# A change to a kernel

A Trainium2 kernel in Tile. Each change is traced through the code before it is run; then its result is given, and at the end why.

## The inputs

From the reference program:

~~~python
kernel_name = 'mk_xattn_ffn_d2_seqx_r4_b32a1e'
~~~

The reference program's inputs, by name, type and shape:

~~~text
x: float32 [32, 128, 256]
ctx_1024: float32 [32, 128, 256]
mask_BxSxS2_ik1: int32 [32, 128, 128]
L0_ffn_w_gate: float32 [768, 256]
L0_ffn_w_up: float32 [768, 256]
L0_ffn_w_down: float32 [256, 768]
L1_xattn_Wq: float32 [256, 1024]
L1_xattn_bq: float32 [1024]
L1_xattn_Wk: float32 [256, 1024]
L1_xattn_bk: float32 [1024]
L1_xattn_Wv: float32 [256, 1024]
L1_xattn_bv: float32 [1024]
L1_xattn_Wo: float32 [1024, 256]
L1_xattn_bo: float32 [256]
L1_xattn_ln_gamma: float32 [256]
L1_xattn_ln_beta: float32 [256]
L1_ffn_W1: float32 [8, 256, 1024]
L1_ffn_b1: float32 [8, 1024]
L1_ffn_W2: float32 [8, 1024, 256]
L1_ffn_b2: float32 [8, 256]
L1_ffn_Wr: float32 [256, 8]
L1_ffn_br: float32 [8]
~~~

## The kernel

This version passes the check below. Parts that the changes do not touch are left out, as marked.

~~~python
from contextlib import ExitStack
import concourse.bass as bass
import concourse.tile as tile
from concourse import bass_isa, mybir
from concourse.masks import make_identity
from concourse._compat import with_exitstack
F32 = mybir.dt.float32
I32 = mybir.dt.int32
U32 = mybir.dt.uint32
I16 = mybir.dt.int16
U16 = mybir.dt.uint16
AF = mybir.ActivationFunctionType
ALU = mybir.AluOpType
AX = mybir.AxisListType
PSUM = bass.MemoryType.PSUM
DRAM = bass.MemoryType.DRAM
P = 128
# ... lines 18 to 21 left out
def bc(ap, axis, n):
    u = ap.unsqueeze(axis)
    shape = list(u.shape)
    shape[axis] = n
    return u.to_broadcast(shape)
@with_exitstack
def tile_xattn_ffn_d2(
# ... lines 29 to 43 left out
    bo,
    gamma,
    beta,
    w1b,
    w2,
    b2,
    wr,
    br,
    out,
):
    nc = tc.nc
    B, S, D = x.shape
    KD = D // P
    H0 = 16
    HD0 = D // H0
    I0 = w_gate.shape[0]
    M0 = I0 // P
    HD1 = 64
    D1 = H0 * HD1
    M1 = D1 // P
    E = b2.shape[0]
    FF = 1024
    MF = FF // P
    NB = (B * S - E) // P + E
# ... lines 68 to 75 stand in the diff
    make_identity(nc, ident)
    neghalf = const.tile([P, 4], F32, name="neghalf")
    nc.gpsimd.memset(neghalf, -0.5)
    kacc = const.tile([E, D], F32, name="kacc")
    def ln_stats(tiles, n, tag):
        mv = small.tile([P, n, 2], F32, tag=f"mv{tag}", name=f"mv{tag}")
        for i, t in enumerate(tiles):
            st = small.tile([P, 6], F32, tag=f"st{tag}", name=f"st{tag}")
            nc.vector.bn_stats(st, t)
            nc.vector.bn_aggr(mv[:, i, :], st)
        ve = small.tile([P, n], F32, tag=f"ve{tag}", name=f"ve{tag}")
        nc.vector.tensor_scalar_add(ve, mv[:, :, 1], EPS)
        rstd = small.tile([P, n], F32, tag=f"rs{tag}", name=f"rs{tag}")
        nc.gpsimd.tensor_tensor(rstd, ve, neghalf[:, :n], ALU.pow)
        return mv, rstd
    def ln_apply(dst, src, mv, rstd, i):
        nc.vector.tensor_scalar(
            dst, src, mv[:, i, 0:1], rstd[:, i : i + 1], ALU.subtract, ALU.mult
        )
    def global_absmax(parts, name):
        m = const.tile([P, 1], F32, name=f"m_{name}")
        nc.vector.tensor_reduce(m, parts, AX.X, ALU.max)
        g = const.tile([P, 1], F32, name=f"g_{name}")
        nc.gpsimd.partition_all_reduce(g, m, P, bass_isa.ReduceOp.max)
        return g
    def scale_of(g, factor, name):
        s = const.tile([P, 1], F32, name=f"s_{name}")
        nc.vector.tensor_scalar(s, g, factor / QMAX, TINY, ALU.mult, ALU.max)
# ... lines 104 to 106 left out
    xqp = tc.tile_pool(name="xqp", bufs=1, side="right")
    xqT = xqp.__enter__().tile([P, KD, B * P], F32, name="xqT")
    wpool = tc.tile_pool(name="w0", bufs=1, side="left")
    wp = wpool.__enter__()
    wuT = wp.tile([P, KD, I0], F32, name="wuT")
    wgT = wp.tile([P, KD, I0], F32, name="wgT")
    wdT = wp.tile([P, M0, D], F32, name="wdT")
    with (
        tc.tile_pool(name="xn1p", bufs=1, side="left") as xnp,
        tc.tile_pool(name="aload", bufs=2, side="left") as ld,
        tc.tile_pool(name="awork", bufs=2, side="left") as wk_,
        tc.tile_pool(name="a_sc", bufs=2, space=PSUM) as psc,
        tc.tile_pool(name="a_pt", bufs=2, space=PSUM) as ppt,
        tc.tile_pool(name="a_o", bufs=1, space=PSUM) as po,
        tc.tile_pool(name="a_tr", bufs=1, space=PSUM) as ptr,
    ):
        xn1 = xnp.tile([P, B, D], F32, name="xn1")
        amax_x = xnp.tile([P, B], F32, name="amax_x")
# ... lines 125 to 127 left out
        nc.gpsimd.affine_select(
            out=bmask, in_=bmask, pattern=[[-HD0, hpc]], compare_op=ALU.is_ge,
            fill=0.0, base=0, channel_multiplier=1,
        )
        nc.gpsimd.affine_select(
            out=bmask, in_=bmask, pattern=[[HD0, hpc]], compare_op=ALU.is_ge,
            fill=0.0, base=HD0 - 1, channel_multiplier=-1,
        )
        other = xnp.tile([P, E, E], F32, name="other")
        nc.gpsimd.memset(other, 1.0)
        nc.gpsimd.affine_select(
            out=other, in_=other, pattern=[[1, E], [-1, E]], compare_op=ALU.not_equal,
            fill=0.0, base=0, channel_multiplier=0,
        )
        ones8 = xnp.tile([E, E], F32, name="ones8")
        nc.gpsimd.memset(ones8, 1.0)
        groups = B // 4
        def load(g):
# ... lines 146 to 149 left out
            mg = ld.tile([P, 4, P], I32, tag="mg", name="mg")
# ... lines 151 to 153 left out
        def lpbq(w, dst, name):
            no, ni = w.shape
# ... lines 156 to 159 left out
            sc = small.tile([P, a * nb], F32, tag="wsc", name=f"wsc_{name}")
            nc.vector.tensor_reduce(sc, flat, AX.X, ALU.max, apply_absolute_value=True)
            nc.vector.tensor_scalar(sc, sc, 1.0 / 7.0, TINY, ALU.mult, ALU.max)
            inv = small.tile([P, a * nb], F32, tag="winv", name=f"winv_{name}")
            nc.vector.reciprocal(inv, sc)
            wi = ld.tile([P, a * nb, 32], I16, tag="wi", name=f"wi_{name}")
            nc.vector.tensor_tensor(wi, flat, bc(inv, 2, 32), ALU.mult)
            nc.vector.tensor_scalar(wi, wi, 7.0, -8.0, ALU.min, ALU.max)
            nc.vector.tensor_tensor(flat, wi, bc(sc, 2, 32), ALU.mult)
            for k in range(ni // P):
                for a0 in range(0, a, 4):
                    n = min(4, a - a0)
                    ps = ppt.tile([P, 4, P], F32, tag="pt", name="ps_w")
                    for i in range(n):
                        nc.tensor.transpose(
                            ps[:, i, :], wt[:, a0 + i, k * P : (k + 1) * P], ident
                        )
                    nc.scalar.copy(
                        dst[:, k, a0 * P : (a0 + n) * P],
# ... lines 179 to 183 left out
        b2s = xnp.tile([E, D], F32, name="b2s")
        nc.scalar.dma_start(out=b2s, in_=b2)
        rb1 = xnp.tile([P, E, MF], F32, name="rb1")
        nc.scalar.dma_start(
            out=rb1, in_=w1b.rearrange("(e p) f -> p e f", p=P)[:, :, KD * FF :]
        )
        nc.vector.tensor_scalar_max(rb1, rb1, 0.0)
        ps_k = po.tile([P, 512], F32, tag="o", name="ps_b2")
        nc.tensor.matmul(ps_k[:E, :D], lhsT=ones8, rhs=b2s, start=True, stop=True)
        nc.vector.tensor_copy(kacc, ps_k[:E, :D])
        def unrouted(e):
            w2e = ld.tile([P, MF, D], F32, tag="w2e", name="w2e", bufs=1)
            nc.scalar.dma_start(
                out=w2e, in_=w2[e * P : (e + 1) * P, :].rearrange("p (c d) -> p c d", d=D)
            )
            lt = wk_.tile([P, MF, E], F32, tag="lt", name="lt")
            nc.vector.tensor_tensor(
                lt, bc(rb1[:, e, :], 2, E), bc(other[:, e, :], 1, MF), ALU.mult
            )
            ps = ptr.tile([P, 512], F32, tag="tr", name="ps_r")
            for c in range(MF):
                nc.tensor.matmul(
                    ps[:E, :D], lhsT=lt[:, c, :], rhs=w2e[:, c, :],
# ... lines 207 to 212 stand in the diff
            if i == 0:
                xg, cg, mg = loaded.pop(g)
                if g + 1 < groups:
                    loaded[g + 1] = load(g + 1)
                mneg = wk_.tile([P, 4, P], F32, tag="mneg", name="mneg")
                nc.gpsimd.tensor_scalar_mul(mneg, mg, -10000.0)
                mv, rstd = ln_stats([xg[:, n, :] for n in range(4)], 4, "a")
                grp.update(xg=xg, cg=cg, mneg=mneg, mv=mv, rstd=rstd)
            xg, cg = grp["xg"], grp["cg"]
            xn = wk_.tile([P, D], F32, tag="xn", name="xn")
            ln_apply(xn, xg[:, i, :], grp["mv"], grp["rstd"], i)
            tr = ptr.tile([P, 4, P], F32, tag="tr", name="tr")
            for k in range(KD):
                nc.tensor.transpose(tr[:, k, :], xn[:, k * P : (k + 1) * P], ident)
                nc.tensor.transpose(tr[:, 2 + k, :], cg[:, i, k * P : (k + 1) * P], ident)
            qkT = wk_.tile([P, 4, P], F32, tag="qkT", name="qkT")
            nc.vector.tensor_copy(qkT, tr)
            kblk = wk_.tile([P, KD, hpc, P], F32, tag="kblk", name="kblk")
            for k in range(KD):
                nc.gpsimd.tensor_tensor(
                    kblk[:, k], bc(qkT[:, 2 + k, :], 1, hpc), bc(bmask, 2, P), ALU.mult
                )
            sums = small.tile([P, H0], F32, tag="sums", name="sums")
# ... lines 236 to 239 left out
        def scores(s, k):
# ... lines 241 to 246 left out
            sc = wk_.tile([P, hpc, P], F32, tag="sc", name="sc")
            nc.vector.tensor_tensor(sc, sc_ps, bc(s["mneg"], 1, hpc), ALU.add)
            nmax = small.tile([P, hpc], F32, tag="nmax", name="nmax")
            nc.vector.tensor_reduce(nmax, sc, AX.X, ALU.max, negate=True)
            pr = wk_.tile([P, hpc, P], F32, tag="pr", name="pr")
            for h in range(hpc):
                hh = k * hpc + h
                nc.scalar.activation(
                    pr[:, h, :], sc[:, h, :], AF.Exp, bias=nmax[:, h : h + 1],
# ... lines 256 to 258 left out
        def values(s, k):
            pr = s["pr"].pop(k)
            prT = wk_.tile([P, hpc, P], F32, tag="prT", name="prT")
            for j in range(0, hpc, 4):
                pt = ppt.tile([P, 4, P], F32, tag="pt", name="pt")
                for h in range(4):
                    nc.tensor.transpose(pt[:, h, :], pr[:, j + h, :], ident)
# ... lines 266 to 269 left out
            if k == 0:
                s["o"] = po.tile([P, 512], F32, tag="o", name="o_ps")
# ... lines 272 to 277 left out
        def finish(s, b):
            rsum = small.tile([P, H0], F32, tag="rsum", name="rsum")
            nc.vector.reciprocal(rsum, s["sums"])
            x1 = wk_.tile([P, D], F32, tag="x1", name="x1")
            nc.vector.tensor_tensor(
                x1.rearrange("p (h d) -> p h d", d=HD0),
                s["o"][:, :D].rearrange("p (h d) -> p h d", d=HD0),
                bc(rsum, 2, HD0), ALU.mult,
            )
            nc.gpsimd.tensor_tensor(x1, x1, s["x"], ALU.add)
            nc.sync.dma_start(out=x1_d[b], in_=x1)
            mv1, rstd1 = ln_stats([x1], 1, "b")
            ln_apply(xn1[:, b, :], x1, mv1, rstd1, 0)
            nc.vector.tensor_reduce(
                amax_x[:, b : b + 1], xn1[:, b, :], AX.X, ALU.max,
# ... lines 293 to 297 left out
        for b in range(B):
            for k in range(KD):
                if k == 0 and b + 1 < B:
                    states[b + 1] = pre(b + 1)
                nb, nk = divmod(b * KD + k + 1, KD)
                if nb < B:
                    scores(states[nb], nk)
                values(states[b], k)
            finish(states.pop(b), b)
            if b % 4 == 3 and b // 4 < E:
                unrouted(b // 4)
        s_x, i_x = scale_of(global_absmax(amax_x, "x"), 1.0, "x")
        for b in range(B):
            q16 = wk_.tile([P, D], I16, tag="q16", name="q16")
            nc.vector.tensor_scalar_mul(q16, xn1[:, b, :], i_x)
            xq = wk_.tile([P, D], F32, tag="xq", name="xq")
            nc.scalar.activation(xq, q16, AF.Copy, scale=s_x)
            pt = ppt.tile([P, 4, P], F32, tag="pt", name="pt_x")
            for k in range(KD):
                nc.tensor.transpose(pt[:, k, :], xq[:, k * P : (k + 1) * P], ident)
            nc.vector.tensor_copy(xqT[:, :, b * P : (b + 1) * P], pt[:, :KD, :])
    TB = 512
    NT = B * P // TB
    with (
        tc.tile_pool(name="u16p", bufs=1, side="left") as up,
        tc.tile_pool(name="r1p", bufs=NT, side="left") as rp,
        tc.tile_pool(name="b_mm", bufs=4, space=PSUM) as pmm,
        tc.tile_pool(name="b_dn", bufs=3, space=PSUM) as pdn,
    ):
# ... lines 327 to 330 left out
        def absmax(n, t, r):
            for i in range(2):
                nc.vector.tensor_reduce(
                    amax[n][:, t, i : i + 1], r[:, i * HM : (i + 1) * HM, :], AX.XY,
                    ALU.max, apply_absolute_value=True,
                )
        def project(wT, n):
            tiles = []
            for t in range(NT):
                r = rp.tile([P, M0, TB], F32, tag="r1", name="r1")
                for m in range(M0):
                    ps = pmm.tile([P, TB], F32, tag="mm", name="ps_mm")
                    for k in range(KD):
                        nc.tensor.matmul(
                            ps, lhsT=wT[:, k, m * P : (m + 1) * P],
                            rhs=xqT[:, k, t * TB : (t + 1) * TB],
                            start=(k == 0), stop=(k == KD - 1),
# ... lines 348 to 350 left out
                tiles.append(r)
# ... lines 352 to 357 left out
        for t in range(NT):
            u = up.tile([P, M0, TB], I16, tag=f"u16_{t}", name=f"u16_{t}")
            nc.vector.tensor_scalar_mul(u, ups[t], i_u)
            u16.append(u)
# ... lines 362 to 364 left out
        with tc.tile_pool(name="bel", bufs=2, side="right") as el:
            for t in range(NT):
                for i in range(2):
# ... lines 368 to 374 left out
                    nc.vector.scalar_tensor_tensor(r, g16, s_g, s16, ALU.mult, ALU.mult)
# ... lines 376 to 379 left out
            for t in range(NT):
                for i in range(2):
# ... lines 382 to 384 left out
                    nc.vector.scalar_tensor_tensor(
                        r, g16, s_s, u16[t][:, i * HM : (i + 1) * HM, :], ALU.mult, ALU.mult
# ... lines 387 to 389 left out
        nc.vector.tensor_tensor(
            g_o, global_absmax(flat(amax["o"]), "o"), s_u, ALU.mult
        )
        s_o, i_o = scale_of(g_o, 1.0, "o")
        k_o = const.tile([P, 1], F32, name="k_o")
        nc.vector.tensor_tensor(k_o, i_o, s_u, ALU.mult)
        with tc.tile_pool(name="bdn", bufs=2, side="right") as dn:
            for t in range(NT):
                for i in range(2):
                    cols = slice(i * 256, (i + 1) * 256)
                    b0 = t * 4 + i * 2
                    x1 = dn.tile([P, 2, D], F32, tag="x1", name="x1r")
                    nc.sync.dma_start(out=x1, in_=x1_d[b0 : b0 + 2].rearrange("b s d -> s b d"))
                    o16 = dn.tile([P, M0, 256], I16, tag="o16", name="o16")
                    nc.vector.tensor_scalar_mul(o16, gates[t][:, :, cols], k_o)
                    oq = dn.tile([P, M0, 256], F32, tag="oq", name="oq")
                    nc.scalar.activation(oq, o16, AF.Copy, scale=s_o)
                    x2 = dn.tile([P, 2, D], F32, tag="x2", name="x2")
                    ps = pdn.tile([P, 2, D], F32, tag="dn", name="ps_dn")
                    for j in range(2):
                        for m in range(M0):
                            nc.tensor.matmul(
                                ps[:, j, :], lhsT=oq[:, m, j * P : (j + 1) * P],
                                rhs=wdT[:, m, :], start=(m == 0), stop=(m == M0 - 1),
                            )
                    nc.vector.tensor_tensor(x2, ps, x1, ALU.add)
# ... lines 416 to 423 stand in the diff
    nc.vector.tensor_copy(iota, iota_i)
    with (
        tc.tile_pool(name="cw", bufs=1, side="left") as cw,
        tc.tile_pool(name="cqkv", bufs=2, side="left") as qkv,
        tc.tile_pool(name="cld", bufs=2, side="left") as ld,
        tc.tile_pool(name="cwork", bufs=2, side="left") as wk_,
        tc.tile_pool(name="c_mm", bufs=2, space=PSUM) as pmm,
        tc.tile_pool(name="c_sc", bufs=2, space=PSUM) as psc,
        tc.tile_pool(name="c_pt", bufs=2, space=PSUM) as ppt,
        tc.tile_pool(name="c_o", bufs=2, space=PSUM) as po,
    ):
        wq_s = cw.tile([P, KD, D1], F32, name="wq_s")
        wk_s = cw.tile([P, KD, D1], F32, name="wk_s")
        wv_s = cw.tile([P, KD, D1], F32, name="wv_s")
        for t_, w_ in ((wq_s, wq), (wk_s, wk), (wv_s, wv)):
            nc.scalar.dma_start(out=t_, in_=w_.rearrange("(k p) n -> p k n", p=P))
        wo_s = cw.tile([P, M1, D], F32, name="wo_s")
        nc.scalar.dma_start(out=wo_s, in_=wo.rearrange("(m p) d -> p m d", p=P))
        wr_s = cw.tile([P, KD, E], F32, name="wr_s")
        nc.scalar.dma_start(out=wr_s, in_=wr.rearrange("(k p) e -> p k e", p=P))
        bqk = cw.tile([P, 2, M1], F32, name="bqk")
        with nc.allow_non_contiguous_dma(reason="biases by partition, 4 KB each"):
            nc.scalar.dma_start(out=bqk[:, 0, :], in_=bq.rearrange("(m p) -> p m", p=P))
            nc.scalar.dma_start(out=bqk[:, 1, :], in_=bk.rearrange("(m p) -> p m", p=P))
        rows = {}
# ... lines 449 to 454 stand in the diff
            b0 = g * G
            x2 = ld.tile([P, G, D], F32, tag="x2", name="x2c")
            nc.sync.dma_start(out=x2, in_=x2_d[b0 : b0 + G].rearrange("b s d -> s b d"))
            cg = ld.tile([P, G, D], F32, tag="cg", name="cgc")
            nc.sync.dma_start(out=cg, in_=cx[b0 : b0 + G].rearrange("b s d -> s b d"))
            return x2, cg
        def project_c(g, x2, cg, s):
            r = wk_.tile([P, G, D], F32, tag="r", name="r")
            mv, rstd = ln_stats([x2[:, i, :] for i in range(G)], G, "c")
            for i in range(G):
                ln_apply(r[:, i, :], x2[:, i, :], mv, rstd, i)
            rb = wk_.tile([P, G, D], F32, tag="rb", name="rb")
            nc.gpsimd.tensor_tensor(rb, r, bc(rows["bo"], 1, G), ALU.add)
            rT = wk_.tile([P, KD, TG], F32, tag="rT", name="rT")
            cT = wk_.tile([P, KD, TG], F32, tag="cT", name="cT")
            qT = qkv.tile([P, M1, TG], F32, tag="qT", name="qT")
            kT = qkv.tile([P, M1, TG], F32, tag="kT", name="kT")
            v = qkv.tile([P, G, D1], F32, tag="v", name="v")
            s.update(x2=x2, rb=rb, qT=qT, kT=kT, v=v)
            for src, dst in ((cg, cT), (r, rT)):
                pt = pmm.tile([P, KD, TG], F32, tag="mm", name="pt_c")
                for k in range(KD):
                    for i in range(G):
                        nc.tensor.transpose(
                            pt[:, k, i * P : (i + 1) * P],
                            src[:, i, k * P : (k + 1) * P], ident,
                        )
                nc.vector.tensor_copy(dst, pt)
            yield
            for m in range(M1):
                ps = pmm.tile([P, 2, TG], F32, tag="mm", name="ps_qk")
                for j, (w_, src) in enumerate(((wk_s, cT), (wq_s, rT))):
                    for k in range(KD):
                        nc.tensor.matmul(
                            ps[:, j, :], lhsT=w_[:, k, m * P : (m + 1) * P],
                            rhs=src[:, k, :], start=(k == 0), stop=(k == KD - 1),
                        )
                nc.scalar.activation(
                    kT[:, m, :], ps[:, 0, :], AF.Identity, bias=bqk[:, 1, m : m + 1]
                )
                nc.vector.tensor_scalar(
                    qT[:, m, :], ps[:, 1, :], bqk[:, 0, m : m + 1], HD1**-0.5,
                    ALU.add, ALU.mult,
                )
                yield
            for i in range(G):
                for n in range(0, D1, 512):
                    ps = pmm.tile([P, 512], F32, tag="mm", name="ps_v")
                    for k in range(KD):
                        nc.tensor.matmul(
                            ps, lhsT=cT[:, k, i * P : (i + 1) * P],
                            rhs=wv_s[:, k, n : n + 512],
                            start=(k == 0), stop=(k == KD - 1),
                        )
                    nc.vector.tensor_tensor(
                        v[:, i, n : n + 512], ps, rows["bv"][:, n : n + 512], ALU.add
                    )
                    yield
        def scores_c(s, i, hf, u):
            tok = slice(i * P, (i + 1) * P)
            pr = wk_.tile([P, 8, P], F32, tag="pr", name="pr_c")
            sums = small.tile([P, 8], F32, tag="sumsc", name="sumsc")
            u.update(pr=pr, sums=sums)
            for par in range(2):
# ... lines 519 to 526 left out
                nmax = small.tile([P, 4], F32, tag="nmaxc", name="nmaxc")
                nc.vector.tensor_reduce(nmax, sc, AX.X, ALU.max, negate=True)
                for mm in range(4):
                    h = 2 * mm + par
                    nc.scalar.activation(
                        pr[:, h, :], sc[:, mm, :], AF.Exp, bias=nmax[:, mm : mm + 1],
                        accum_out=sums[:, h : h + 1],
                    )
        def transpose_c(u):
            rsum = small.tile([P, 8], F32, tag="rsumc", name="rsumc")
            nc.vector.reciprocal(rsum, u["sums"])
            prT = wk_.tile([P, 8, P], F32, tag="prT", name="prT_c")
            u.update(rsum=rsum, prT=prT)
            for j in range(0, 8, 4):
                pt = ppt.tile([P, 4, P], F32, tag="pt", name="pt_p")
                for h in range(4):
                    nc.tensor.transpose(pt[:, h, :], u["pr"][:, j + h, :], ident)
# ... lines 544 to 547 left out
        def values_c(s, i, hf, u):
            o_ps = po.tile([P, 8, HD1], F32, tag="o", name="o_c")
# ... lines 550 to 554 left out
                )
            o_s = wk_.tile([P, 4, P], F32, tag="o_s", name="o_s")
            nc.vector.tensor_tensor(
                o_s.rearrange("p m (r d) -> p (m r) d", d=HD1), o_ps,
                bc(u["rsum"], 2, HD1), ALU.mult,
            )
            u["o_s"] = o_s
        def out_transpose_c(hf, u, oT):
            pt = ppt.tile([P, 4, P], F32, tag="pt", name="pt_o")
            for mm in range(4):
                nc.tensor.transpose(pt[:, mm, :], u["o_s"][:, mm, :], ident)
            nc.scalar.copy(oT[:, hf * 4 : hf * 4 + 4, :], pt)
        def finish_c(s, b, oT):
            i = b % G
            y_ps = po.tile([P, 512], F32, tag="o", name="y_ps")
            for m in range(M1):
                nc.tensor.matmul(
                    y_ps[:, :D], lhsT=oT[:, m, :], rhs=wo_s[:, m, :],
                    start=(m == 0), stop=(m == M1 - 1),
                )
            y = wk_.tile([P, D], F32, tag="y", name="y")
            nc.vector.tensor_tensor(y, y_ps[:, :D], s["rb"][:, i, :], ALU.add)
            mv1, rstd1 = ln_stats([y], 1, "d")
# ... lines 578 to 589 stand in the diff
                nc.tensor.transpose(pt[:, k, :], xn[:, k * P : (k + 1) * P], ident)
            xnT = wk_.tile([P, KD, P], F32, tag="xnT", name="xnT")
            nc.scalar.copy(xnT, pt[:, :KD, :])
            l_ps = po.tile([P, 512], F32, tag="o", name="l_ps")
            for k in range(KD):
                nc.tensor.matmul(
                    l_ps[:, :E], lhsT=xnT[:, k, :], rhs=wr_s[:, k, :],
                    start=(k == 0), stop=(k == KD - 1),
                )
            lg = small.tile([P, E], F32, tag="lg", name="lg")
            nc.vector.tensor_tensor(lg, l_ps[:, :E], rows["br"], ALU.add)
            top = small.tile([P, 8], F32, tag="top", name="top")
            nc.vector.max(top, lg)
            idx = small.tile([P, 8], U32, tag="idx", name="idx")
# ... lines 604 to 610 stand in the diff
        groups_ = {0: {}}
        for _ in project_c(0, *load_c(0), groups_[0]):
            pass
        ahead = load_c(1)
        units = {0: {}}
        scores_c(groups_[0], 0, 0, units[0])
        oTs, late, steps = {}, {}, iter(())
        for n in range(N):
            b, hf = divmod(n, 2)
            g, i = divmod(b, G)
            if i == 0 and hf == 0 and g + 1 < NG:
                groups_[g + 1] = {}
                steps = project_c(g + 1, *ahead, groups_[g + 1])
                if g + 2 < NG:
                    ahead = load_c(g + 2)
            if hf == 0:
                oTs[b] = wk_.tile([P, M1, P], F32, tag="oT", name="oT")
            transpose_c(units[n])
            if i == G - 1 and hf == 1:
                for _ in steps:
                    pass
            if n + 1 < N:
                nb, nhf = divmod(n + 1, 2)
                units[n + 1] = {}
                scores_c(groups_[nb // G], nb % G, nhf, units[n + 1])
            for _ in range(per):
                next(steps, None)
            values_c(groups_[g], i, hf, units[n])
            if n > 0:
                pb, phf = divmod(n - 1, 2)
# ... lines 641 to 812 stand in the diff
    "L1_xattn_Wq", "L1_xattn_bq", "L1_xattn_Wk", "L1_xattn_bk",
    "L1_xattn_Wv", "L1_xattn_bv", "L1_xattn_Wo", "L1_xattn_bo",
    "L1_xattn_ln_gamma", "L1_xattn_ln_beta",
    "W1b1", "W2", "L1_ffn_b2", "L1_ffn_Wr", "L1_ffn_br",
]
def _arrays(inputs):
    import numpy as np
    a = {k: np.ascontiguousarray(v) for k, v in inputs.items()}
    w1, b1, w2 = a.pop("L1_ffn_W1"), a.pop("L1_ffn_b1"), a.pop("L1_ffn_W2")
    e, d, h = w1.shape
    a["W1b1"] = np.concatenate(
        [
            w1.reshape(e, d // P, P, h).transpose(0, 2, 1, 3).reshape(e * P, d // P * h),
            b1.reshape(e, h // P, P).transpose(0, 2, 1).reshape(e * P, h // P),
        ],
        axis=1,
    )
    a["W2"] = np.ascontiguousarray(
        w2.reshape(e, h // P, P, d).transpose(0, 2, 1, 3).reshape(e * P, h // P * d)
    )
    return a
def kernel(**inputs):
    import concourse.bacc as _bacc
# ... lines 836 to 839 left out
    for name in _INS:
        a = given[name]
        arrays[f"in_{name}_dram"] = a
        args.append(
            nc.dram_tensor(
                f"in_{name}_dram", a.shape, mybir.dt.from_np(a.dtype), kind="ExternalInput"
            ).ap()
        )
    shape = given["x"].shape
    args.append(nc.dram_tensor("out_0_dram", shape, F32, kind="ExternalOutput").ap())
# ... lines 850 to 853 left out
~~~

## The check

Each version is built for the chip and then run in the instruction-level simulator with its race detector on. The run must end, and the outputs must be finite and agree with the reference within bounds. A version can fail by a data race, a semaphore race, a deadlock, NaN or inf, wrong values, a read of memory that it has not written, or a refusal by the build. The simulator fills memory that was never written with NaN and refuses most reads of bytes that still belong to an earlier tile. Tile gives a tile its slot at its first write; tiles of one tag take their slots in the order in which the code first writes them, while other ready work may be reordered; a deadlock over slots is found when the kernel is built.

## Change 1, to the kernel above

~~~diff
--- before.py
+++ after.py
@@ -68,8 +68,11 @@
     dram = ctx.enter_context(tc.tile_pool(name="dram", bufs=1, space=DRAM))
     x1_d = dram.tile([B, P, D], F32, name="x1_d")
     x2_d = dram.tile([B, P, D], F32, name="x2_d")
-    xn_d = dram.tile([B * P, D], F32, name="xn_d")
-    ys_d = dram.tile([NB * P, D], F32, name="ys_d")
+    W = 2 * D
+    rows_d = dram.tile([B * P, W], F32, name="rows_d")
+    NC = E * B
+    toks_d = dram.tile([NC * P, 1], F32, name="toks_d")
+    kacc_d = dram.tile([E, D], F32, name="kacc_d")
     const = ctx.enter_context(tc.tile_pool(name="const", bufs=1, side="left"))
     small = ctx.enter_context(tc.tile_pool(name="small", bufs=4, side="left"))
     ident = const.tile([P, P], F32, name="ident")
@@ -207,6 +210,8 @@
                     start=(c == 0), stop=(c == MF - 1),
                 )
             nc.vector.tensor_tensor(kacc, ps[:E, :D], kacc, ALU.add)
+            if e == E - 1:
+                nc.sync.dma_start(out=kacc_d, in_=kacc)
         loaded = {0: first}
         def pre(b):
             g, i = divmod(b, 4)
@@ -416,8 +421,29 @@
                     nc.sync.dma_start(out=x2_d[b0 : b0 + 2].rearrange("b s d -> s b d"), in_=x2)
     wpool.__exit__(None, None, None)
     res = ctx.enter_context(tc.tile_pool(name="res", bufs=1, side="left"))
-    x3 = res.tile([P, B, D], F32, name="x3")
-    onehot = res.tile([P, B, E], F32, name="onehot")
+    tid_i = res.tile([P, B], I32, name="tid_i")
+    nc.gpsimd.iota(tid_i, pattern=[[P, B]], base=0, channel_multiplier=1)
+    tid = res.tile([P, B], F32, name="tid")
+    nc.vector.tensor_copy(tid, tid_i)
+    ones = res.tile([P, P], F32, name="ones")
+    nc.gpsimd.memset(ones, 1.0)
+    below = res.tile([P, P], F32, name="below")
+    nc.gpsimd.affine_select(
+        out=below, in_=ones, pattern=[[1, P]], compare_op=ALU.is_gt,
+        fill=0.0, base=0, channel_multiplier=-1,
+    )
+    first_i = res.tile([P, E], I32, name="first_i")
+    nc.gpsimd.iota(first_i, pattern=[[B * P, E]], base=0, channel_multiplier=0)
+    first_r = res.tile([P, E], F32, name="first_r")
+    nc.vector.tensor_copy(first_r, first_i)
+    free = res.tile([P, E], F32, name="free")
+    nc.vector.tensor_copy(free, first_r)
+    NW, NP, NX = 3, 2, 4
+    W1N = w1b.shape[1]
+    w1s = [res.tile([P, W1N], F32, name=f"w1s{i}") for i in range(NP)]
+    w2s = [res.tile([P, MF * D], F32, name=f"w2s{i}") for i in range(NP)]
+    kbs = [res.tile([P, D], F32, name=f"kb{i}") for i in range(NP)]
+    xbs = [res.tile([P, W], F32, name=f"xb{i}") for i in range(NX)]
     iota_i = res.tile([P, P], I32, name="iota_i")
     nc.gpsimd.iota(iota_i, pattern=[[1, P]], base=0, channel_multiplier=0)
     iota = res.tile([P, P], F32, name="iota")
@@ -449,6 +475,19 @@
         for n, v in (("bv", bv), ("bo", bo), ("gamma", gamma), ("beta", beta), ("br", br)):
             rows[n] = cw.tile([P, v.shape[0]], F32, name=f"row_{n}")
             nc.scalar.dma_start(out=rows[n], in_=v.partition_broadcast(P))
+        for i in range(NP):
+            nc.scalar.dma_start(out=w1s[i], in_=w1b[0:P, :])
+            nc.scalar.dma_start(out=w2s[i], in_=w2[0:P, :])
+            nc.scalar.dma_start(
+                out=kbs[i], in_=kacc_d[0:1, :].rearrange("e d -> (e d)").partition_broadcast(P)
+            )
+        for i in range(NX):
+            nc.gpsimd.memset(xbs[i], 0.0)
+        far_i = cw.tile([P, NC], I32, name="far_i")
+        nc.gpsimd.iota(far_i, pattern=[[1, NC]], base=2 * B * P, channel_multiplier=NC)
+        far = cw.tile([P, NC], F32, name="far")
+        nc.vector.tensor_copy(far, far_i)
+        nc.sync.dma_start(out=toks_d.rearrange("(p c) o -> p (c o)", p=P), in_=far)
         G = 2
         TG = G * P
         def load_c(g):
@@ -578,12 +617,13 @@
             ln_apply(y, y, mv1, rstd1, 0)
             nc.gpsimd.tensor_tensor(y, y, rows["gamma"], ALU.mult)
             nc.gpsimd.tensor_tensor(y, y, rows["beta"], ALU.add)
-            nc.gpsimd.tensor_tensor(x3[:, b, :], y, s["x2"][:, i, :], ALU.add)
-            xn = wk_.tile([P, D], F32, tag="xn", name="xn_c")
-            mv2, rstd2 = ln_stats([x3[:, b, :]], 1, "e")
-            ln_apply(xn, x3[:, b, :], mv2, rstd2, 0)
-            nc.sync.dma_start(out=xn_d[b * P : (b + 1) * P, :], in_=xn)
-            return xn
+            row = wk_.tile([P, W], F32, tag="row", name="row", bufs=3)
+            x3 = row[:, :D]
+            nc.gpsimd.tensor_tensor(x3, y, s["x2"][:, i, :], ALU.add)
+            mv2, rstd2 = ln_stats([x3], 1, "e")
+            ln_apply(row[:, D:], x3, mv2, rstd2, 0)
+            nc.sync.dma_start(out=rows_d[b * P : (b + 1) * P, :], in_=row)
+            return row[:, D:]
         def route(b, xn):
             pt = ppt.tile([P, 4, P], F32, tag="pt", name="pt_n")
             for k in range(KD):
@@ -604,7 +644,25 @@
             nc.vector.max_index(idx, top, lg)
             idf = small.tile([P, 1], F32, tag="idf", name="idf")
             nc.vector.tensor_copy(idf, idx[:, 0:1])
-            nc.vector.tensor_scalar(onehot[:, b, :], iota[:, :E], idf, None, ALU.is_equal)
+            onehot = small.tile([P, E], F32, tag="onehot", name="onehot")
+            nc.vector.tensor_scalar(onehot, iota[:, :E], idf, None, ALU.is_equal)
+            return b, onehot
+        def place(b, onehot):
+            c_ps = po.tile([P, 512], F32, tag="o", name="c_ps")
+            nc.tensor.matmul(c_ps[:, :E], lhsT=below, rhs=onehot, start=True, stop=True)
+            nc.tensor.matmul(c_ps[:, E : 2 * E], lhsT=ones, rhs=onehot, start=True, stop=True)
+            at = small.tile([P, E], F32, tag="at", name="at")
+            nc.vector.tensor_tensor(at, c_ps[:, :E], free, ALU.add)
+            nc.vector.tensor_tensor(free, c_ps[:, E : 2 * E], free, ALU.add)
+            nc.vector.tensor_tensor(at, at, onehot, ALU.mult)
+            slot = small.tile([P, 1], F32, tag="slot", name="slot")
+            nc.vector.tensor_reduce(slot, at, AX.X, ALU.add)
+            slot_i = small.tile([P, 1], I32, tag="slot_i", name="slot_i")
+            nc.vector.tensor_copy(slot_i, slot)
+            nc.gpsimd.indirect_dma_start(
+                out=toks_d, out_offset=bass.IndirectOffsetOnAxis(ap=slot_i, axis=0),
+                in_=tid[:, b : b + 1], in_offset=None,
+            )
         NG = B // G
         N = B * 2
         per = 4
@@ -641,172 +699,159 @@
                 if phf == 1:
                     late[pb] = finish_c(groups_[pb // G], pb, oTs.pop(pb))
                 elif pb > 0:
-                    route(pb - 1, late.pop(pb - 1))
+                    place(*route(pb - 1, late.pop(pb - 1)))
             out_transpose_c(hf, units.pop(n), oTs[b])
         late[B - 1] = finish_c(groups_[NG - 1], B - 1, oTs.pop(B - 1))
         for b in sorted(late):
-            route(b, late[b])
+            place(*route(b, late[b]))
+    FAR = float(1 << 20)
     with (
         tc.tile_pool(name="dr", bufs=1, side="left") as dr,
-        tc.tile_pool(name="dw", bufs=2, side="left") as dw,
         tc.tile_pool(name="dwork", bufs=3, side="left") as wk_,
+        tc.tile_pool(name="d_tr", bufs=2, space=PSUM) as ptr,
+        tc.tile_pool(name="d_h", bufs=2, space=PSUM) as ph,
+        tc.tile_pool(name="d_y", bufs=2, space=PSUM) as py,
     ):
-        slot_i = dr.tile([P, B], I32, name="slot_i")
+        for i in range(NP, NW):
+            w1s.append(dr.tile([P, W1N], F32, name=f"w1s{i}"))
+            w2s.append(dr.tile([P, MF * D], F32, name=f"w2s{i}"))
+            kbs.append(dr.tile([P, D], F32, name=f"kb{i}"))
+        pid_i = dr.tile([P, 1], I32, name="pid_i")
+        nc.gpsimd.iota(pid_i, pattern=[[0, 1]], base=0, channel_multiplier=1)
+        pid = dr.tile([P, 1], F32, name="pid")
+        nc.vector.tensor_copy(pid, pid_i)
+        zero = dr.tile([P, E], F32, name="zero")
+        nc.gpsimd.memset(zero, 0.0)
+        toks = dr.tile([P, NC // P, P], F32, name="toks")
+        nc.sync.dma_start(out=toks, in_=toks_d.rearrange("(k c p) o -> c k (p o)", p=P, c=P))
+        col0 = dr.tile([P, E], F32, name="col0")
+        nc.vector.tensor_scalar_mul(col0, first_r, 1.0 / P)
+        cnt = dr.tile([P, E], F32, name="cnt")
+        nc.vector.tensor_tensor(cnt, free, first_r, ALU.subtract)
+        nblk = dr.tile([P, E], I32, name="nblk")
+        nc.vector.tensor_scalar(nblk, cnt, 63.5, 1.0 / P, ALU.add, ALU.mult)
+        nblk_f = dr.tile([P, E], F32, name="nblk_f")
+        nc.vector.tensor_scalar_max(nblk_f, nblk, 1.0)
+        endb = dr.tile([P, E], F32, name="endb")
+        nc.vector.tensor_tensor_scan(endb, nblk_f, zero, 0.0, ALU.add, ALU.add)
+        base = dr.tile([P, E], F32, name="base")
+        nc.vector.tensor_tensor(base, endb, nblk_f, ALU.subtract)
+        ge = dr.tile([P, NB, E], F32, name="ge")
+        nc.vector.tensor_tensor(ge, bc(iota[:, :NB], 2, E), bc(endb, 1, NB), ALU.is_ge)
+        eb = dr.tile([P, NB], F32, name="eb")
+        nc.vector.tensor_reduce(eb, ge, AX.X, ALU.add)
+        nc.vector.tensor_scalar_min(eb, eb, float(E - 1))
+        held = dr.tile([P, NB], F32, name="held")
+        nc.vector.memset(held[:, :NW], 0.0)
+        nc.vector.tensor_scalar(held[:, :NP], eb[:, :NP], 0.0, FAR, ALU.is_equal, ALU.mult)
+        nc.vector.tensor_tensor(held[:, NW:], eb[:, NW:], eb[:, : NB - NW], ALU.is_equal)
+        nc.vector.tensor_scalar_mul(held[:, NW:], held[:, NW:], FAR)
+        krow_i = dr.tile([P, NB], I32, name="krow_i")
+        nc.vector.tensor_tensor(krow_i, eb, held, ALU.add)
+        nc.vector.tensor_scalar_add(held, held, pid)
+        wrow_i = dr.tile([P, NB], I32, name="wrow_i")
+        nc.vector.scalar_tensor_tensor(wrow_i, eb, float(P), held, ALU.mult, ALU.add)
+        shift = dr.tile([P, E], F32, name="shift")
+        nc.vector.tensor_tensor(shift, col0, base, ALU.subtract)
+        own = dr.tile([P, NB, E], F32, name="own")
+        nc.vector.tensor_tensor(
+            own, bc(iota[:, :E], 1, NB), bc(eb, 2, E), ALU.is_equal
+        )
+        nc.vector.tensor_tensor(own, own, bc(shift, 1, NB), ALU.mult)
+        col = dr.tile([P, NB], F32, name="col")
+        nc.vector.tensor_reduce(col, own, AX.X, ALU.add)
+        nc.vector.tensor_tensor(col, col, iota[:, :NB], ALU.add)
+        pick = dr.tile([P, NC // P, NB], F32, name="pick")
+        for k in range(NC // P):
+            nc.vector.tensor_scalar(
+                pick[:, k, :], col, float(-k * P), pid, ALU.add, ALU.is_equal
+            )
+        tok_ps = ptr.tile([P, 2, P], F32, tag="tr", name="tok_ps")
+        for k in range(NC // P):
+            nc.tensor.matmul(
+                tok_ps[:, 0, :NB], lhsT=toks[:, k, :], rhs=pick[:, k, :],
+                start=(k == 0), stop=(k == NC // P - 1),
+            )
         tok_i = dr.tile([P, NB], I32, name="tok_i")
-        wrow_i = dr.tile([P, NB], I32, name="wrow_i")
-        sel = dr.tile([E, NB, P], F32, name="sel")
-        with (
-            tc.tile_pool(name="rt", bufs=1, side="right") as rt,
-            tc.tile_pool(name="rtw", bufs=4, side="right") as rtw,
-            tc.tile_pool(name="d_rt", bufs=1, space=PSUM) as prt,
-        ):
-            ones = rt.tile([P, P], F32, name="ones")
-            nc.gpsimd.memset(ones, 1.0)
-            below = rt.tile([P, P], F32, name="below")
-            nc.gpsimd.affine_select(
-                out=below, in_=ones, pattern=[[1, P]], compare_op=ALU.is_gt,
-                fill=0.0, base=0, channel_multiplier=-1,
-            )
-            oh = onehot.rearrange("p b e -> p (b e)")
-            cnt_ps = prt.tile([P, B, E], F32, name="cnt_ps")
-            nc.tensor.matmul(
-                cnt_ps.rearrange("p b e -> p (b e)"), lhsT=ones, rhs=oh, start=True, stop=True
-            )
-            pre_ps = prt.tile([P, B, E], F32, name="pre_ps")
-            nc.tensor.matmul(
-                pre_ps.rearrange("p b e -> p (b e)"), lhsT=below, rhs=oh, start=True, stop=True
-            )
-            cnt = rt.tile([P, E, B], F32, name="cnt")
-            nc.vector.tensor_copy(cnt, cnt_ps.rearrange("p b e -> p e b"))
-            zero = rt.tile([P, B], F32, name="zero")
-            nc.gpsimd.memset(zero, 0.0)
-            cum = rt.tile([P, E, B], F32, name="cum")
-            for e in range(E):
-                nc.vector.tensor_tensor_scan(
-                    cum[:, e, :], cnt[:, e, :], zero, 0.0, ALU.add, ALU.add
-                )
-            nblk = rt.tile([P, E], I32, name="nblk")
-            nc.vector.tensor_scalar(
-                nblk, cum[:, :, B - 1], 63.5, 1.0 / P, ALU.add, ALU.mult
-            )
-            nblk_f = rt.tile([P, E], F32, name="nblk_f")
-            nc.vector.tensor_copy(nblk_f, nblk)
-            endb = rt.tile([P, E], F32, name="endb")
-            nc.vector.tensor_tensor_scan(endb, nblk_f, zero[:, :E], 0.0, ALU.add, ALU.add)
-            base = rt.tile([P, E], F32, name="base")
-            nc.vector.tensor_tensor(base, endb, nblk_f, ALU.subtract)
-            nc.vector.tensor_scalar_mul(base, base, float(P))
-            off = rt.tile([P, E, B], F32, name="off")
-            nc.vector.tensor_tensor(off, cum, cnt, ALU.subtract)
-            nc.vector.tensor_tensor(off, off, bc(base, 2, B), ALU.add)
-            pos = rt.tile([P, B, E], F32, name="pos")
-            nc.vector.tensor_tensor(
-                pos, pre_ps, off.rearrange("p e b -> p b e"), ALU.add
-            )
-            nc.vector.tensor_tensor(pos, pos, onehot, ALU.mult)
-            slot = rt.tile([P, B], F32, name="slot")
-            nc.vector.tensor_reduce(slot, pos, AX.X, ALU.add)
-            nc.vector.tensor_copy(slot_i, slot)
-            sd_i = rt.tile([P, B], I32, name="sd_i")
-            nc.vector.tensor_single_scalar(sd_i, slot_i, 7, ALU.arith_shift_right)
-            sd = rt.tile([P, B], F32, name="sd")
-            nc.vector.tensor_copy(sd, sd_i)
-            sm_i = rt.tile([P, B], I32, name="sm_i")
-            nc.vector.tensor_single_scalar(sm_i, slot_i, P - 1, ALU.bitwise_and)
-            sm = rt.tile([P, B], F32, name="sm")
-            nc.vector.tensor_copy(sm, sm_i)
-            tid_i = rt.tile([P, B], I32, name="tid_i")
-            nc.gpsimd.iota(tid_i, pattern=[[P, B]], base=0, channel_multiplier=1)
-            tid = rt.tile([P, B], F32, name="tid")
-            nc.vector.tensor_copy(tid, tid_i)
-            tok_ps = prt.tile([P, NB], F32, name="tok_ps")
-            for b in range(B):
-                at = rtw.tile([P, P], F32, tag="at", name="at")
-                nc.vector.tensor_scalar(at, iota, sm[:, b : b + 1], None, ALU.is_equal)
-                ids = rtw.tile([P, NB], F32, tag="ids", name="ids")
-                nc.vector.tensor_scalar(
-                    ids, iota[:, :NB], sd[:, b : b + 1], tid[:, b : b + 1],
-                    ALU.is_equal, ALU.mult,
-                )
-                nc.tensor.matmul(tok_ps, lhsT=at, rhs=ids, start=(b == 0), stop=(b == B - 1))
-            nc.vector.tensor_copy(tok_i, tok_ps)
-            ge = rt.tile([P, NB, E], F32, name="ge")
-            nc.vector.tensor_tensor(
-                ge, bc(iota[:, :NB], 2, E), bc(endb, 1, NB), ALU.is_ge
-            )
-            eb = rt.tile([P, NB], F32, name="eb")
-            nc.vector.tensor_reduce(eb, ge, AX.X, ALU.add)
-            nc.vector.tensor_scalar_min(eb, eb, float(E - 1))
-            pid_i = rt.tile([P, 1], I32, name="pid_i")
-            nc.gpsimd.iota(pid_i, pattern=[[0, 1]], base=0, channel_multiplier=1)
-            pid = rt.tile([P, 1], F32, name="pid")
-            nc.vector.tensor_copy(pid, pid_i)
-            nc.vector.tensor_scalar(wrow_i, eb, float(P), pid, ALU.mult, ALU.add)
-            nc.vector.tensor_scalar(
-                sel, bc(eb[:E, :], 2, P), pid[:E, :], None, ALU.is_equal
-            )
-        def gather(dst, table, idx):
+        nc.vector.tensor_copy(tok_i, tok_ps[:, 0, :NB])
+        def gather(dst, table, idx, bound):
             nc.gpsimd.indirect_dma_start(
                 out=dst, out_offset=None, in_=table,
                 in_offset=bass.IndirectOffsetOnAxis(ap=idx, axis=0),
-            )
-        with (
-            tc.tile_pool(name="d_tr", bufs=1, space=PSUM) as ptr,
-            tc.tile_pool(name="d_h", bufs=2, space=PSUM) as ph,
-            tc.tile_pool(name="d_y", bufs=2, space=PSUM) as py,
-        ):
-            W1N = w1b.shape[1]
+                bounds_check=bound, oob_is_err=False,
+            )
+        out_rows = out.rearrange("b s d -> (b s) d")
+        def fetch(j):
+            gather(xbs[j % NX], rows_d, tok_i[:, j : j + 1], B * P - 1)
+        def fetch_w(j):
+            gather(w1s[j % NW], w1b, wrow_i[:, j : j + 1], E * P - 1)
+            gather(w2s[j % NW], w2, wrow_i[:, j : j + 1], E * P - 1)
+            gather(kbs[j % NW], kacc_d, krow_i[:, j : j + 1], E - 1)
+        def turn(j):
+            xb = xbs[j % NX]
+            tr = ptr.tile([P, KD, P], F32, tag="tr", name="tr_d")
+            for k in range(KD):
+                nc.tensor.transpose(tr[:, k, :], xb[:, D + k * P : D + (k + 1) * P], ident)
+            xbT = wk_.tile([P, KD, P], F32, tag="xbT", name="xbT")
+            nc.vector.tensor_copy(xbT, tr)
+            xk = wk_.tile([P, D], F32, tag="xk", name="xk")
+            nc.vector.tensor_tensor(xk, xb[:, :D], kbs[j % NW], ALU.add)
+            return xbT, xk
+        def inner(j, xbT):
+            wb = w1s[j % NW]
+            hT = wk_.tile([P, MF, P], F32, tag="hT", name="hT")
+            for q in range(2):
+                h_ps = ph.tile([P, 4, P], F32, tag="h", name="h_ps")
+                for c4 in range(4):
+                    c = q * 4 + c4
+                    for k in range(KD):
+                        nc.tensor.matmul(
+                            h_ps[:, c4, :],
+                            lhsT=wb[:, k * FF + c * P : k * FF + (c + 1) * P],
+                            rhs=xbT[:, k, :], start=(k == 0), stop=(k == KD - 1),
+                        )
+                for c4 in range(4):
+                    c = q * 4 + c4
+                    b1c = wb[:, KD * FF + c : KD * FF + c + 1]
+                    if c4 < 2:
+                        nc.scalar.activation(
+                            hT[:, c, :], h_ps[:, c4, :], AF.Relu, bias=b1c
+                        )
+                    else:
+                        nc.vector.tensor_scalar(
+                            hT[:, c, :], h_ps[:, c4, :], b1c, 0.0, ALU.add, ALU.max
+                        )
+            return hT
+        def outer(j, hT, xk):
+            w2t = w2s[j % NW].rearrange("p (c d) -> p c d", d=D)
+            y_ps = py.tile([P, 512], F32, tag="y", name="y_d")
+            for c in range(MF):
+                nc.tensor.matmul(
+                    y_ps[:, :D], lhsT=hT[:, c, :], rhs=w2t[:, c, :],
+                    start=(c == 0), stop=(c == MF - 1),
+                )
+            yb = wk_.tile([P, D], F32, tag="yb", name="yb")
+            nc.vector.tensor_tensor(yb, y_ps[:, :D], xk, ALU.add)
+            nc.gpsimd.indirect_dma_start(
+                out=out_rows, out_offset=bass.IndirectOffsetOnAxis(ap=tok_i[:, j : j + 1], axis=0),
+                in_=yb, in_offset=None, bounds_check=B * P - 1, oob_is_err=False,
+            )
+        with tc.manual_schedule(engines={mybir.EngineType.PE}):
+            for j in range(NX - 1):
+                fetch(j)
+            for j in range(NW):
+                fetch_w(j)
+            nxt = turn(0)
             for j in range(NB):
-                xb = wk_.tile([P, D], F32, tag="xb", name="xb")
-                gather(xb, xn_d, tok_i[:, j : j + 1])
-                w1t = dw.tile([P, W1N], F32, tag="w1t", name="w1t")
-                gather(w1t, w1b, wrow_i[:, j : j + 1])
-                w2t = dw.tile([P, MF, D], F32, tag="w2t", name="w2t")
-                gather(w2t.rearrange("p c d -> p (c d)"), w2, wrow_i[:, j : j + 1])
-                tr = ptr.tile([P, KD, P], F32, tag="tr", name="tr_d")
-                for k in range(KD):
-                    nc.tensor.transpose(tr[:, k, :], xb[:, k * P : (k + 1) * P], ident)
-                xbT = wk_.tile([P, KD, P], F32, tag="xbT", name="xbT")
-                nc.vector.tensor_copy(xbT, tr)
-                hT = wk_.tile([P, MF, P], F32, tag="hT", name="hT")
-                for q in range(2):
-                    h_ps = ph.tile([P, 4, P], F32, tag="h", name="h_ps")
-                    for c4 in range(4):
-                        c = q * 4 + c4
-                        for k in range(KD):
-                            nc.tensor.matmul(
-                                h_ps[:, c4, :],
-                                lhsT=w1t[:, k * FF + c * P : k * FF + (c + 1) * P],
-                                rhs=xbT[:, k, :], start=(k == 0), stop=(k == KD - 1),
-                            )
-                    for c4 in range(4):
-                        c = q * 4 + c4
-                        b1c = w1t[:, KD * FF + c : KD * FF + c + 1]
-                        if q == 0:
-                            nc.scalar.activation(
-                                hT[:, c, :], h_ps[:, c4, :], AF.Relu, bias=b1c
-                            )
-                        else:
-                            nc.vector.tensor_scalar(
-                                hT[:, c, :], h_ps[:, c4, :], b1c, 0.0, ALU.add, ALU.max
-                            )
-                y_ps = py.tile([P, 512], F32, tag="y", name="y_d")
-                for c in range(MF):
-                    nc.tensor.matmul(
-                        y_ps[:, :D], lhsT=hT[:, c, :], rhs=w2t[:, c, :],
-                        start=(c == 0), stop=False,
-                    )
-                nc.tensor.matmul(
-                    y_ps[:, :D], lhsT=sel[:, j, :], rhs=kacc, start=False, stop=True
-                )
-                yb = wk_.tile([P, D], F32, tag="yb", name="yb")
-                nc.vector.tensor_copy(yb, y_ps[:, :D])
-                nc.sync.dma_start(out=ys_d[j * P : (j + 1) * P, :], in_=yb)
-        for b in range(B):
-            yt = wk_.tile([P, D], F32, tag="yt", name="yt", bufs=6)
-            gather(yt, ys_d, slot_i[:, b : b + 1])
-            nc.vector.tensor_tensor(yt, yt, x3[:, b, :], ALU.add)
-            nc.sync.dma_start(out=out[b], in_=yt)
+                xbT, xk = nxt
+                hT = inner(j, xbT)
+                if j + 1 < NB:
+                    nxt = turn(j + 1)
+                if j + NX - 1 < NB:
+                    fetch(j + NX - 1)
+                outer(j, hT, xk)
+                if j + NW < NB:
+                    fetch_w(j + NW)
 _INS = [
     "x", "ctx_1024", "mask_BxSxS2_ik1",
     "L0_ffn_w_gate", "L0_ffn_w_up", "L0_ffn_w_down",
~~~

### Trace

1. The hunks, in order.
- DRAM: `xn_d` and `ys_d` go; `rows_d [B*P, 2D]`, `toks_d [NC*P, 1]`, `kacc_d [E, D]` come.
- `unrouted`: a store of `kacc` at the last expert.
- `res`: `x3` and the old `onehot` go; `tid`, `ones`, `below`, `first_r`, `free`, two `w1s`/`w2s`/`kbs`, four `xbs` come.
- Start of the attention phase: preloads, memsets, and the `far` fill of `toks_d`.
- `finish_c`: tag `row`, bufs 3. `route` returns a one-hot; `place` adds two matmuls in tag `o` and a scatter.
- Last phase: rewritten with bounded gathers, rotating buffers, a direct scatter to `out`, and `manual_schedule` on PE.

2. Sizes. The KD use of `tr[:, 2 + k]` gives D = 256 and KD = 2. `b // 4 < E` reaches every expert only when B is at least 32. With E = 8 and B = 32, NB = 31 + 8 = 39, NC = 256, NC // P = 2, W = 512 and W1N = 2*1024 + 8 = 2056.

3. Is `kacc_d` complete when stored? `unrouted(b // 4)` runs for b = 3, 7, ..., 31, so e = 7 is last and follows the other adds. The DMA stands after that add, and `kbs` is loaded later through the tracked tile `kacc_d`. Closed.

4. Table fill. `far[p, c] = 8192 + 256p + c` goes to `"(p c) o -> p (c o)"`, so entry i holds 8192 + i, up to 40959. All 32768 entries are written before any scatter, and fp32 holds the values exactly.

5. `place`. `below[p, j]` is 1 where j - p > 0, so `c_ps[:, :E]` is the exclusive rank within the batch and the `ones` product is the count. Does the second `start=True` in the bank hurt the first result? The Trainium skill says that `first_mm` clears bits, not data; the first product is finished and nothing later accumulates onto it. `at` reads `free` before `free` is increased, both on VectorE over tracked tiles. Slot = e*4096 + rank, and rank is at most 4095, so regions never meet and indices within one scatter are unique. `free` is initialised from `first_r`. Closed.

6. Order of routes. n = 2 finishes batch 0; n = 3 routes it; n = 63 routes 30; the tail finishes and routes 31. At most two `row` tiles are pending against bufs 3. In tag `o` with 2 slots, `l_ps` is freed by `lg`, and `c_ps` waits only for `onehot`, which comes from that chain. No cycle appears.

7. Blocks. `nblk` rounds (cnt + 63.5)/128: 0 gives 0.496, 1 gives 0.504, 128 gives 1.496, 129 gives 1.504, so it is the ceiling; `max(…, 1)` keeps one block per expert. Can the total pass 39? With all experts populated it is at most 31 + 8. All tokens on one gives 32 + 7. One empty expert gives 31 + 7 + 1. All are 39. For spare j, `eb` is clipped to 7 and col = 224 + j - base_7, with base_7 at least 7, so at most 224 + 31 = 255. Inside the table.

8. Token selection. `toks[c, k, p]` is entry k*16384 + c*128 + p. `pick[c, k, j]` is 1 when col_j - 128k = c. The product over c gives `tok[p, j]` = entry col_j*128 + p. The two k terms form one start/stop group. Unused entries stay at 8192 or more, beyond the bound 4095.

9. Weight slots. `held` is FAR when eb[j] = eb[j-3], or for j < 2 when eb = 0. Slots 0 and 1 were preloaded with expert 0's rows `w1b[0:P]`, `w2[0:P]` and `kacc_d[0:1]`. Does slot 2, made in `dr`, get read unwritten? `memset(held[:, :NW], 0.0)` leaves held[2] = 0, so j = 2 always has in-bounds indices 128*eb + pid and loads all partitions. `krow_i` is taken before `pid` is added to `held`, so it is eb or eb + 2^20, the same on each partition. `wrow_i` is eb*128 + pid, plus FAR when held; below 2^24, exact.

10. Could the large index matter? 2^20 * 2056 elements exceeds 2^31 if an offset were formed before the check. `bounds_check` is given in rows (E*P - 1). The Trainium skill does not say how the product is formed; a small risk remains.

11. Rotation. Before the loop: x blocks 0-2, weights 0-2. At trip 0, `turn(1)`, then `fetch(3)` into slot 3, `outer(0)`, `fetch_w(3)` into slot 0 after its last read. At trip 10, `fetch(13)` writes xbs[1], last read by `turn(9)` one trip earlier; `fetch_w(13)` writes slot 1, used by block 10. At trip 35 `fetch(38)` is last for x and `fetch_w(38)` last for weights. Trip 38 fetches nothing. Each data buffer is tracked, so WAR waits follow program order.

12. Padding rows. A skipped gather leaves `xbs` rows at the memset zero or earlier tokens, so they stay finite. Their results are skipped by the scatter bound. Every token 0..4095 appears in one block, hence every row of `out` is written once; scatters from different blocks name disjoint real rows, and a race by bytes is absent.

13. Arithmetic. The row is `x3` then its normalised copy; `turn` transposes columns from D, and `xk` = x3 + kacc[e]. `yb` = W2 product + xk, equal to the old sum with `sel`. `x3` is copied into `xk` before `xbs` is reused.

14. PSUM and slots in the last phase: 2 + 2 + 2 banks. `tok_ps` and `tr_d` are both 1 KiB in tag `tr`. On PE the order is turn(0), inner(0), turn(1), outer(0), inner(1); `xbT`, `xk`, `hT`, `yb` have 3 slots and at most two blocks live. No wait points forward to a later PE instruction.

15. Space in the attention phase, bytes per partition. `res`: 1376 small and masks + 16448 + 16384 + 2048 + 8192 + 1024 iota = 45472. `cw`: 40096 + 2048 far = 42144. `cqkv`: 49152. `cld`: 8192. `cwork`: 24576*2 + 6144 = 55296, the unprinted `sc` being in PSUM. Sum 200256. `const` about 1568 + 700; `small` about 1536*4 = 6144, with I0 = 768. Total near 208700 against about 208 KiB. That leaves about 4 KiB, with some const tiles unprinted. `xqT` (32 KiB) cannot be live here even before the change, when the sum was already near 191000. Placing only NP = 2 sets here and the third in `dr` keeps the printed sum under the limit.

16. Weighing. Index algebra, slot rotation and initialisation all close. Remaining risks are the narrow SBUF margin first, then the offset of a held index. The riskiest new access is the read of a weight buffer whose gather was skipped; the `held[:, :NP]` line with the expert-0 preloads, and `memset(held[:, :NW], 0.0)` for slot 2, close it. The forecast is a pass.

Verdict before the run: it passes the check (chance of passing: 75 in 100).

### Result

The version passed the check. It also gave the right result on a Trainium2 chip.

## Why change 1 passed

A near version produced NaN or inf:

~~~text
output 0 (32, 128, 256): relative error nan (under 2e-2 is asked for); farthest at (0, 1, 0): nan for -1.336747646331787; 356608 of 1048576 elements are not finite
~~~

From that version to this one (the hunks that bear on the fault; 10 others are left out):

~~~diff
--- before.py
+++ after.py
@@ -613,12 +620,10 @@
             row = wk_.tile([P, W], F32, tag="row", name="row", bufs=3)
             x3 = row[:, :D]
-            nc.gpsimd.memset(row[:, 2 * D :], 0.0)
-            nc.gpsimd.tensor_copy(row[:, 2 * D : 2 * D + 1], tid[:, b : b + 1])
             nc.gpsimd.tensor_tensor(x3, y, s["x2"][:, i, :], ALU.add)
             mv2, rstd2 = ln_stats([x3], 1, "e")
-            ln_apply(row[:, D : 2 * D], x3, mv2, rstd2, 0)
-            return row
-        def route(b, row):
-            xn = row[:, D : 2 * D]
+            ln_apply(row[:, D:], x3, mv2, rstd2, 0)
+            nc.sync.dma_start(out=rows_d[b * P : (b + 1) * P, :], in_=row)
+            return row[:, D:]
+        def route(b, xn):
             pt = ppt.tile([P, 4, P], F32, tag="pt", name="pt_n")
             for k in range(KD):
@@ -746,29 +752,27 @@
         wrow_i = dr.tile([P, NB], I32, name="wrow_i")
         nc.vector.scalar_tensor_tensor(wrow_i, eb, float(P), held, ALU.mult, ALU.add)
+        shift = dr.tile([P, E], F32, name="shift")
+        nc.vector.tensor_tensor(shift, col0, base, ALU.subtract)
         own = dr.tile([P, NB, E], F32, name="own")
         nc.vector.tensor_tensor(
             own, bc(iota[:, :E], 1, NB), bc(eb, 2, E), ALU.is_equal
         )
-        last = dr.tile([P, E], F32, name="last")
-        nc.vector.tensor_tensor(last, base, cnt, ALU.add)
-        sel = dr.tile([P, NB, E], F32, name="sel")
-        nc.vector.tensor_tensor(sel, own, bc(last, 1, NB), ALU.mult)
-        lim = dr.tile([P, NB], F32, name="lim")
-        nc.vector.tensor_reduce(lim, sel, AX.X, ALU.add)
-        nc.vector.tensor_tensor(lim, lim, j128, ALU.subtract)
-        valid = dr.tile([P, NB], F32, name="valid")
-        nc.vector.tensor_scalar(valid, lim, pid, None, ALU.is_gt)
-        none = dr.tile([P, NB], F32, name="none")
-        nc.vector.tensor_scalar(none, valid, -FAR, FAR, ALU.mult, ALU.add)
-        shift = dr.tile([P, E], F32, name="shift")
-        nc.vector.tensor_tensor(shift, first_r, base, ALU.subtract)
-        nc.vector.tensor_tensor(sel, own, bc(shift, 1, NB), ALU.mult)
-        xrow = dr.tile([P, NB], F32, name="xrow")
-        nc.vector.tensor_reduce(xrow, sel, AX.X, ALU.add)
-        nc.vector.tensor_tensor(xrow, xrow, j128, ALU.add)
-        nc.vector.tensor_scalar_add(xrow, xrow, pid)
-        xrow_i = dr.tile([P, NB], I32, name="xrow_i")
-        nc.vector.tensor_tensor(xrow_i, xrow, none, ALU.add)
-        nc.vector.tensor_scalar(none, none, pid, None, ALU.add)
+        nc.vector.tensor_tensor(own, own, bc(shift, 1, NB), ALU.mult)
+        col = dr.tile([P, NB], F32, name="col")
+        nc.vector.tensor_reduce(col, own, AX.X, ALU.add)
+        nc.vector.tensor_tensor(col, col, iota[:, :NB], ALU.add)
+        pick = dr.tile([P, NC // P, NB], F32, name="pick")
+        for k in range(NC // P):
+            nc.vector.tensor_scalar(
+                pick[:, k, :], col, float(-k * P), pid, ALU.add, ALU.is_equal
+            )
+        tok_ps = ptr.tile([P, 2, P], F32, tag="tr", name="tok_ps")
+        for k in range(NC // P):
+            nc.tensor.matmul(
+                tok_ps[:, 0, :NB], lhsT=toks[:, k, :], rhs=pick[:, k, :],
+                start=(k == 0), stop=(k == NC // P - 1),
+            )
+        tok_i = dr.tile([P, NB], I32, name="tok_i")
+        nc.vector.tensor_copy(tok_i, tok_ps[:, 0, :NB])
         def gather(dst, table, idx, bound):
             nc.gpsimd.indirect_dma_start(
@@ -791,12 +795,7 @@
             xbT = wk_.tile([P, KD, P], F32, tag="xbT", name="xbT")
             nc.vector.tensor_copy(xbT, tr)
-            to = wk_.tile([P, 1], I32, tag="to", name="to")
-            nc.vector.tensor_scalar(
-                to, xb[:, 2 * D : 2 * D + 1], valid[:, j : j + 1],
-                none[:, j : j + 1], ALU.mult, ALU.add,
-            )
             xk = wk_.tile([P, D], F32, tag="xk", name="xk")
             nc.vector.tensor_tensor(xk, xb[:, :D], kbs[j % NW], ALU.add)
-            return xbT, to, xk
+            return xbT, xk
         def inner(j, xbT):
             wb = w1s[j % NW]
@@ -835,5 +834,5 @@
             nc.vector.tensor_tensor(yb, y_ps[:, :D], xk, ALU.add)
             nc.gpsimd.indirect_dma_start(
-                out=out_rows, out_offset=bass.IndirectOffsetOnAxis(ap=to, axis=0),
+                out=out_rows, out_offset=bass.IndirectOffsetOnAxis(ap=tok_i[:, j : j + 1], axis=0),
                 in_=yb, in_offset=None, bounds_check=B * P - 1, oob_is_err=False,
             )
~~~

The easiest place to break is the row to which each block result goes. `out` is written only by the last scatter, so each of the 4096 tokens must be named once, exactly. Here `far` fills `toks_d` with numbers of 8192 and up, `place` overwrites a token's slot with `tid`, and `pick` selects block columns into `tok_i`. That tile indexes both the gather and the scatter. Nothing is added to a real token number, and padding exceeds `B * P - 1`, so it is skipped.

The near version carried the token number in the row and masked it with `to = xb[...] * valid + none`. After `nc.vector.tensor_scalar(none, none, pid, None, ALU.add)`, `none` is `pid`, not 0, for a valid row. The row for token t on partition p therefore went to t + p: some rows collided, some passed the bound, others were never written and kept the simulator's NaN.

The message fits: 356608 / 256 = 1393 whole rows missing. Token 0 has rank 0, partition 0, and stays at row 0; (0, 1, 0) is reported NaN. The message names no instruction, but the arithmetic follows from the code: a scatter writes only the rows its indices name.

The trace in hindsight. The forecast was right. Steps 8 and 12 decided it: the token table gives exact token numbers, padding lies past the bound, and every row of `out` is named once.

Step 11 is false in "last read by `turn(9)` one trip earlier": `turn(j + 1)` runs `turn(9)` in trip 8, two trips before `fetch(13)` in trip 10. The reuse is still sound.

Step 15 rested on unprinted const tiles and an unprinted `sc`; the build settles that the space suffices. The doubt of step 10 about the held index is settled for these shapes by the simulator and by the chip run.

To carry over. When a kernel drops its final dense store and scatters straight to the output with masked indices, work out the index of a valid row with real numbers, including what the mask term adds, and show that the valid indices cover every output row once.
